# A change to a kernel

A Trainium2 kernel in raw Bass. Each change is traced through the code before it is run; then its result is given, and at the end why.

## The inputs

From the reference program:

~~~python
kernel_name = 'mk_gnn_preln_d1_gnn_r8_7d2c9c'
~~~

The reference program's inputs, by name, type and shape:

~~~text
x: float32 [6250, 128]
src: int32 [100000]
dst: int32 [100000]
edge_type_8: int32 [100000]
node_type_8: int32 [6250]
L0_gnn_Wk: float32 [2, 8, 128, 128]
L0_gnn_Wq: float32 [2, 8, 128, 128]
L0_gnn_Wv: float32 [2, 8, 128, 128]
L0_gnn_Wa: float32 [2, 8, 128, 128]
L0_gnn_pri: float32 [2, 8, 8]
L0_gnn_Watt: float32 [2, 8, 8, 16, 16]
L0_gnn_Wmsg: float32 [2, 8, 8, 16, 16]
L0_gnn_skip: float32 [2, 8]
L0_gnn_ln_g: float32 [2, 128]
L0_gnn_ln_b: float32 [2, 128]
L0_gnn_Wff: float32 [128, 128]
L0_gnn_bff: float32 [128]
~~~

## The kernel

This version passes the check below. Parts that the changes do not touch are left out, as marked.

~~~python
import concourse.bass as bass
from concourse import mybir
from contextlib import ExitStack
F32 = mybir.dt.float32
BF16 = mybir.dt.bfloat16
I32 = mybir.dt.int32
ALU = mybir.AluOpType
ACT = mybir.ActivationFunctionType
AX = mybir.AxisListType
P = 128
N = 6250
E = 100000
D = 128
H = 8
HS = D // H
TN = 8
R = 8
L = 2
NT = 50
NP = NT * P
TT = N // P + TN
AWAY = 1e6
G = 14
GH = G * H
B = 56
U = 3
T = B * G
EP = T * P
Q = 112
K7 = T // Q
W = K7 * P
NB = 16
BIG = 1e30
EPS = 1e-5
NOWHERE = 200
class Signals(dict):
    def __init__(self, sem, stage):
        self.sem, self.stage = sem, stage
# ... lines 39 to 44 left out
def constants(nc, sb, sem, weights):
# ... lines 46 to 55 left out
    c["before"] = sb("before", [P, P])
# ... lines 57 to 63 left out
    with nc.sbuf_tensor("iota_i", [P, P], I32) as iota_i, nc.Block() as block:
        @block.gpsimd
        def _(pool):
            g = nc.gpsimd
            g.memset(c["ones"][:, :], 1.0).then_inc(made, 1)
            g.iota(iota_i[:, :], [[1, P]], base=0, channel_multiplier=0).then_inc(made, 1)
            g.iota(c["number_i"][:, :], [[0, 1]], base=0, channel_multiplier=1).then_inc(made, 1)
            pool.wait_ge(made, 3)
            one = c["ones"]
            g.affine_select(out=c["ident"][:, :], in_=one[:, :], compare_op=ALU.is_equal, fill=0.0, base=0,
                            pattern=[[1, P]], channel_multiplier=-1).then_inc(made, 1)
            g.affine_select(out=c["before"][:, :], in_=one[:, :], compare_op=ALU.is_ge, fill=0.0, base=-1,
                            pattern=[[1, P]], channel_multiplier=-1).then_inc(made, 1)
            g.affine_select(out=c["head_of_feature"][:, :], in_=one[0:H, :], compare_op=ALU.is_ge, fill=0.0,
                            base=0, pattern=[[1, D]], channel_multiplier=-HS).then_inc(made, 1)
            g.affine_select(out=c["tile_mask"][:, :], in_=one[0:GH, 0:G], compare_op=ALU.is_ge, fill=0.0,
                            base=0, pattern=[[-H, G]], channel_multiplier=1).then_inc(made, 1)
            pool.wait_ge(made, 7)
            g.affine_select(out=c["head_of_feature"][:, :], in_=c["head_of_feature"][:, :], compare_op=ALU.is_ge,
                            fill=0.0, base=HS - 1, pattern=[[-1, D]], channel_multiplier=HS).then_inc(made, 1)
            g.affine_select(out=c["tile_mask"][:, :], in_=c["tile_mask"][:, :], compare_op=ALU.is_ge,
                            fill=0.0, base=H - 1, pattern=[[H, G]], channel_multiplier=-1).then_inc(made, 1)
        @block.vector
        def _(dve):
            dve.wait_ge(made, 9)
            nc.vector.tensor_copy(c["number"][:, :], c["number_i"][:, :]).then_inc(copied, 1)
            nc.vector.tensor_copy(c["row"][:, :], iota_i[:, :]).then_inc(copied, 1)
            nc.vector.tensor_copy(c["type_iota"][:, :], iota_i[:, 0:TN]).then_inc(copied, 1)
            nc.vector.tensor_reduce(c["head_of_row"][:, :],
                                    c["ident"][0:GH, 0:GH].rearrange("p (g h) -> p h g", h=H),
                                    axis=AX.X, op=ALU.add).then_inc(copied, 1)
# ... lines 95 to 101 left out
def edge_lists(nc, c, sem, x, ntype, dst, src, etype, edge_dst, edge_key, unsorted, tab, scratch, weights):
    full = E // W
    rest = E - full * W
    EVEN = 96
    s = Signals(sem, "lists")
    with ExitStack() as st:
        sb = lambda n, sh, d=F32: st.enter_context(nc.sbuf_tensor(n, sh, d))
        pb = lambda n, sh: st.enter_context(nc.psum_tensor(n, sh, F32))
# ... lines 110 to 128 left out
            def _(sp):
                whole = N // P
                sp.wait_ge(s["filled"], 1)
                sp.dma_start(type_row[0:whole, :], ntype[0:whole * P].rearrange("(t p) -> t p", p=P)).then_inc(s["kinds_in"], 16)
                sp.dma_start(type_row[whole:whole + 1, 0:N - whole * P], ntype[whole * P:N].rearrange("(o p) -> o p", o=1)).then_inc(s["kinds_in"], 16)
                for to, of in ((dsts, dst), (srcs, src), (rels, etype)):
                    sp.dma_start(to[0:EVEN, :], of[0:EVEN * W].rearrange("(p w) -> p w", w=W)).then_inc(s["loaded"], 16)
                sp.wait_ge(s["filled"], 5)
                for to, of in ((dsts, dst), (srcs, src), (rels, etype)):
                    sp.dma_start(to[EVEN:full, :], of[EVEN * W:full * W].rearrange("(p w) -> p w", w=W)).then_inc(s["loaded"], 16)
                    sp.dma_start(to[full:full + 1, 0:rest], of[full * W:E].rearrange("(p w) -> p w", p=1)).then_inc(s["loaded"], 16)
                sp.wait_ge(s["loaded"], 144)
                sp.dma_start(edge_dst[1:EP + 1].rearrange("(p w) -> p w", w=W), dsts[:, :]).then_inc(s["stored"], 16)
                sp.dma_start(edge_dst[0:1].rearrange("(p w) -> p w", p=1), lead[:, :]).then_inc(s["stored"], 16)
                sp.wait_ge(s["keyed"], 1)
                sp.dma_start(edge_key.rearrange("(p w) -> p w", w=W), srcs[:, :]).then_inc(s["stored"], 16)
                sp.wait_ge(s["stored"], 48)
                sp.dma_start(prev[:, :], edge_dst[0:EP].rearrange("(p w) -> p w", w=W)).then_inc(s["prev_in"], 16)
                sp.dma_start(scratch["q"].rearrange("(p t) d -> p t d", t=NT), blank_q[:, :, :].to_broadcast([P, NT, D])).then_inc(s["stored"], 16)
                sp.wait_ge(s["stored"], 64)
# ... lines 149 to 194 left out
                then(v.tensor_tensor(order["at"][:, :, :], order["run"][:, :, :], order["all"][:, :, :], ALU.subtract))
                then(v.tensor_tensor(order["at"][:, :, :], order["at"][:, :, :], per_kind(shift_), ALU.add))
                then(v.tensor_tensor(flat(order["at"]), flat(order["at"]), ps_before[:, 0:TN * NT], ALU.add))
                then(v.tensor_tensor(order["at"][:, :, :], order["at"][:, :, :], one_of[:, :, :], ALU.mult))
# ... lines 199 to 234 left out
            def _(pe):
                t = nc.tensor
                pe.wait_ge(s["ready"], 1)
                t.transpose(ps_kind[:, 0:NT], type_f[:, :], c["ident"][0:NT, 0:NT]).then_inc(s["pe"], 1)
                pe.wait_ge(s["ready"], 2)
                kinds = one_of[:, :, :].rearrange("p k t -> p (k t)")
                t.matmul(ps_before[:, 0:TN * NT], c["before"][:, :], kinds, start=True, stop=True)
                t.matmul(ps_all[:, 0:TN * NT], c["ones"][:, :], kinds, start=True, stop=True).then_inc(s["pe"], 1)
                pe.wait_ge(s["ready"], 3)
                for i in range(NT):
                    ins = t.matmul(ps_id[:, 0:2 * TT], tab["at_place"][:, i, :], numbers[:, i, :, :].rearrange("p a t -> p (a t)"),
                                   start=i == 0, stop=i == NT - 1)
                ins.then_inc(s["pe"], 1)
                pe.wait_ge(s["filled"], 7)
                pe.wait_ge(s["counted"], 1)
                t.matmul(ps[:, :], count[:, :], one[:, :], start=True, stop=True).then_inc(s["summed"], 1)
            @block.scalar
            def _(act):
                act.wait_ge(s["filled"], 7 + 2 * L)
                with nc.allow_non_contiguous_dma(reason="small weights, once"):
                    for l in range(L):
                        for i, name in enumerate(("Watt", "Wmsg")):
                            for hd in range(H):
                                at = hd % 2 * HS
                                nc.scalar.dma_start(c["bd"][l][i][hd * HS:(hd + 1) * HS, :, at:at + HS],
                                                    weights[name][l, hd].rearrange("r i o -> i r o")).then_inc(c["relations_in"], 16)
                        for hd in range(H):
                            nc.scalar.dma_start(c["pri"][l][hd * HS:(hd + 1) * HS, :],
                                                weights["pri"][l, hd:hd + 1, :].to_broadcast([HS, R])).then_inc(c["relations_in"], 16)
                        nc.scalar.dma_start(c["skip"][l][:, :], weights["skip"][l:l + 1, :].to_broadcast([P, TN])).then_inc(c["relations_in"], 16)
                        nc.scalar.dma_start(c["gain"][l][:, :], weights["ln_g"][l].rearrange("(d o) -> d o", o=1)).then_inc(c["relations_in"], 16)
                        nc.scalar.dma_start(c["shift"][l][:, :], weights["ln_b"][l].rearrange("(d o) -> d o", o=1)).then_inc(c["relations_in"], 16)
                load_linears(nc.scalar, c, weights, 0)
            @block.gpsimd
            def _(pool):
                nc.gpsimd.memset(tab["x"][:, :, :], 0.0)
def edge_sort(nc, c, sem, edge_dst, edge_key, unsorted, slots):
    s = Signals(sem, "sort")
    C1, C2 = 10, 6
    with ExitStack() as st:
        sb = lambda n, sh, d=F32: st.enter_context(nc.sbuf_tensor(f"s_{n}", sh, d))
        dst, key = sb("dst", [P, T], I32), sb("key", [P, T], I32)
        dstf, number = sb("dstf", [P, T]), sb("number", [P, T])
        after, diag, same = sb("after", [P, P]), sb("diag", [P, P]), sb("same", [P, P])
# ... lines 279 to 281 left out
        ps = st.enter_context(nc.psum_tensor("s_ps", [P, P], F32))
        ps1 = st.enter_context(nc.psum_tensor("s_ps1", [P, 1], F32))
# ... lines 284 to 291 left out
            def _(sp):
                with where_unsorted(sp):
                    sp.dma_start(dst[:, :], by_edge(edge_dst[1:EP + 1])).then_inc(s["loaded"], 16)
                    sp.dma_start(key[:, :], by_edge(edge_key)).then_inc(s["loaded"], 16)
                    sp.wait_ge(s["dv"], 1)
                    sp.dma_start(by_node, zero[:, :]).then_inc(s["slots"], 16)
                    sp.wait_ge(s["put"], 16 * T)
                    sp.dma_start(count[:, :], by_node).then_inc(s["loaded"], 16)
                    sp.wait_ge(s["dv"], 4 + T * C1 + 3)
                    sp.dma_start(by_node, run[:, :]).then_inc(s["slots"], 16)
                    sp.wait_ge(s["slots"], 32)
# ... lines 303 to 353 left out
            def _(pe):
                with where_unsorted(pe):
                    with pe.Fori(0, T) as t:
                        pe.wait_ge(s["dv"], t * C1 + 7)
                        nc.tensor.matmul(ps[:, :], c["ones"][:, :], diag[:, :], start=True, stop=True).then_inc(s["pe"], 1)
                    pe.wait_ge(s["dv"], 4 + T * C1 + 1)
                    nc.tensor.matmul(ps1[:, :], c["before"][:, :], run[:, NT - 1:NT], start=True, stop=True).then_inc(s["pe"], 1)
# ... lines 361 to 394 left out
def edge_tables(nc, c, sem, x, edge_dst, edge_key, tab, scratch):
    s = Signals(sem, "tables")
    with ExitStack() as st:
        sb = lambda n, sh, d=F32: st.enter_context(nc.sbuf_tensor(n, sh, d))
# ... lines 399 to 416 left out
        ps_t = [st.enter_context(nc.psum_tensor(f"e_ps_t{u}", [P, K7 + 1, P], F32)) for u in range(2)]
        ps_h = st.enter_context(nc.psum_tensor("e_ps_h", [P, NT], F32))
        ps_s = st.enter_context(nc.psum_tensor("e_ps_s", [P, 256], F32))
        ps_slot = st.enter_context(nc.psum_tensor("e_ps_slot", [P, 512], F32))
        LOADS = 2
        TL = TT // LOADS
        x_in = [s[f"x_in{n}"] for n in range(LOADS)]
        HALF = B // 2
# ... lines 425 to 534 left out
            def _(act):
                act.wait_ge(s["pe"], 3)
                nc.scalar.activation(tiles_of(lo_t[:, :]), ps_t[1][:, 0:K7, 0:Q], ACT.Copy).then_inc(s["lows"], 1)
            @block.tensor
            def _(pe):
                t = nc.tensor
                pe.wait_ge(s["dv"], 7)
                t.matmul(ps_s[0:Q, 0:1], c["before"][0:Q, 0:Q], cid[:, W - 1:W], start=True, stop=True).then_inc(s["pe"], 1)
                for i, a in enumerate((keyf, lo, hi)):
                    pe.wait_ge(s["dv"], (7, 7, 14)[i])
                    for k in range(K7):
                        last = t.transpose(ps_t[i % 2][:, k, 0:Q], a[:, k * P:(k + 1) * P], c["ident"][0:Q, 0:Q])
                    last.then_inc(s["pe"], 1)
                pe.wait_ge(s["filled"], 1)
                t.matmul(ps_h[:, :], zero_b[:, :], zero_b[:, 0:NT], start=True, stop=False)
                def count(b, u):
                    pe.wait_ge(s["hot"], b * 2 + 2)
                    for g in range(G):
                        last = t.matmul(ps_h[:, :], hot_lo[u][:, :, g], hot_hi[u][:, :, g], start=False, stop=False)
                    last.then_inc(s["counted"], 1)
                with pe.Fori(0, HALF) as i:
                    count(i * 2, 0)
                    count(i * 2 + 1, 1)
                t.matmul(ps_h[:, :], zero_b[:, :], zero_b[:, 0:NT], start=False, stop=True).then_inc(s["counted"], 1)
                pe.wait_ge(s["dv"], 16)
                t.matmul(ps_s[:, 64:64 + NT], c["before"][:, :], has[:, :], start=True, stop=True)
                t.matmul(ps_s[:, 128:128 + NT], c["ones"][:, :], has[:, :], start=True, stop=True).then_inc(s["pe"], 1)
                pe.wait_ge(s["slots"], 2)
                for i in range(NT):
                    last = t.matmul(ps_slot[:, 0:2 * TT], tab["at_place"][:, i, :], slots[:, i, :, :].rearrange("p a t -> p (a t)"),
                                    start=i == 0, stop=i == NT - 1)
                last.then_inc(s["pe"], 1)
            @block.gpsimd
            def _(pool):
                g = nc.gpsimd
                g.memset(zero_b[:, :], 0.0).then_inc(s["filled"], 1)
                g.iota(n_i[:, :], [[P, NT]], base=0, channel_multiplier=1).then_inc(s["filled"], 1)
                g.memset(zero_rank[:, :], 0.0).then_inc(s["pads"], 1)
                g.memset(tab["key"][:, T:T + U * G], 0).then_inc(s["pads"], 1)
                for i in range(TT):
                    g.indirect_dma_start(out=tab["x"][:, i, :], out_offset=None, in_=x[:, :], in_offset=bass.IndirectOffsetOnAxis(ap=tab["id"][:, i:i + 1], axis=0),
                                         bounds_check=N - 1, oob_is_err=False).then_inc(x_in[i // TL], 16)
                for n in range(LOADS):
                    pool.wait_ge(x_in[n], 16 * TL)
FLAG_STEPS = (10, 20, 30, 40)
def node_stage(nc, c, s, own, spent, l, tab, scratch, acc, weights, out):
    first, last = l == 0, l == L
    KV, NQ, AG = 3, 3, 4
    ABOUT = 4
    GROUPS = -(-NT // ABOUT)
    HALF_R = R * 2 * HS
# ... lines 586 to 588 left out
        before = l if signals is not ag_in else l - 1
        return 16 * (before * len(range(at % turns, TT, turns)) + times)
    with ExitStack() as st:
        sb = lambda n, sh, d=F32: st.enter_context(nc.sbuf_tensor(f"n{l}_{n}", sh, d))
        pb = lambda n, sh: st.enter_context(nc.psum_tensor(f"n{l}_{n}", sh, F32))
# ... lines 594 to 622 left out
        def over(step):
            for i in range(-10, TT):
                step(i)
        def real(i):
            return 0 <= i < TT
        def pairs(out_):
            return out_[:, 0:2 * P].rearrange("p (a n) -> p a n", a=2)
        with nc.Block(no_gpsimd_drain=True) as block:
            @block.sync
            def _(sp):
                spent.clear(sp)
                def load(to, of, sm):
                    sp.dma_start(to, of).then_inc(sm, 16)
                if not first:
                    a_d = scratch["agg"].rearrange("(t p) d -> p t d", p=P)
                    for k in range(GROUPS):
                        n = min(ABOUT, NT - k * ABOUT)
                        sp.wait_ge(s["agg_a" if k % 2 else "agg_v"], k // 2 + 1)
                        load(a_d[:, k * ABOUT:k * ABOUT + n, :], agg[:, k * ABOUT:k * ABOUT + n, :], s["agg_out"])
                if last:
                    load(gain_in[:, :], weights["ln_g"][l - 2:l - 1, :].to_broadcast([P, D]), s["w_small"])
                    load(shift_in[:, :], weights["ln_b"][l - 2:l - 1, :].to_broadcast([P, D]), s["w_small"])
                    load(bff[:, :], weights["bff"].rearrange("(o d) -> o d", o=1).to_broadcast([P, D]), s["w_small"])
                    load(wff[:, :], weights["Wff"], s["w_small"])
                    load(xr[:, :, :], scratch["rows"].rearrange("(t p) d -> p t d", p=P), s["xr"])
            @block.vector
            def _(dve):
# ... lines 650 to 673 left out
                def kind(i, ahead):
                    four = regs[i // 4 % 3]
                    if ahead and i % 4 == 0:
                        dve.reg_load(four, tab["tile_type"][0:1, i:i + 4])
                    return dve.snap(four[i % 4], min_val=0, max_val=TN - 1)
# ... lines 679 to 759 left out
                def step(i):
                    if last and real(i):
                        result(i)
                    if real(i + 10) and not first:
                        linear_of(i + 10)
                    if real(i + 2) and not last:
                        weights_of(i + 2)
                    if last and real(i + 9):
                        residual(i + 9)
                    if real(i + 8) and not first:
                        gate(i + 8)
                    if last and real(i + 1):
                        biased(i + 1)
                    if real(i) and not last:
                        rows_out(i, 2)
                        rows_out(i, 3)
                    if first and i in FLAG_STEPS:
                        flags(FLAG_STEPS.index(i))
                    if real(i + 8) and not first:
                        mix(i + 8)
                    if real(i + 3) and (i + 3) % 4 == 0:
                        inverses((i + 3) // 4)
                    if real(i + 3) and not first:
                        normalise(i + 3)
                    if real(i + 8):
# ... lines 785 to 791 left out
            def _(act):
# ... lines 793 to 831 left out
                                 wide[:, q, :].rearrange("p (a r f) -> p a r f", a=2, r=R), ACT.Copy).then_inc(s["kv_a"], 1)
                def projected(i):
                    act.wait_ge(s["qkv"], i + 1)
                    if i >= 2:
                        act.wait_ge(s["rel"], i - 1)
                    a.activation(kv_t[i % 2][:, :, :], pairs(ps_out), ACT.Copy).then_inc(s["kv_t"], 1)
                def queries_out(i):
                    if i >= NQ:
                        act.wait_ge(q_put[i % NQ], count(q_put, i, i // NQ))
                    act.wait_ge(s["qkv"], i + 1)
                    a.activation(q_sb[i % NQ][:, :], ps_out[:, 2 * P:3 * P], ACT.Copy).then_inc(s["q_sb"], 1)
                def step(i):
                    if real(i) and not last:
                        rows_out(i, 0)
                        rows_out(i, 1)
                    if real(i + 1) and not last:
                        projected(i + 1)
                        queries_out(i + 1)
                    if real(i + 2):
                        rows_turned(i + 2)
                    if real(i + 4) and (i + 4) % 4 == 0:
                        root((i + 4) // 4)
                    if real(i + 3) and first:
                        normed(i + 3)
                    if real(i + 9) and not first:
                        silu(i + 9)
                    if real(i + 10) and not first:
                        sums_turned(i + 10)
                over(step)
            @block.tensor
            def _(pe):
                t = nc.tensor
                if not first:
                    for k in range(GROUPS):
                        if k >= 4:
                            pe.wait_ge(s["agg_a" if k % 2 else "agg_v"], k // 2 - 1)
                        for g in range(min(ABOUT, NT - k * ABOUT)):
                            at = (k * ABOUT + g) * P
                            ins = t.transpose(wide[:, k % 4, g * P:(g + 1) * P], acc[:, at:at + P], c["ident"][:, :])
                        ins.then_inc(s["sums_t"], 1)
                def turn_sums(i):
                    pe.wait_ge(ag_in[i % AG], count(ag_in, i, i // AG + 1))
                    if i >= 1:
                        pe.wait_ge(s["ag_t"], i)
                    t.transpose(ps_ag[:, 0:P], ag[i % AG][:, :], c["ident"][:, :]).then_inc(s["ag_ps"], 1)
                def linear(i):
                    pe.wait_ge(s["ag_t"], i + 1)
                    pe.wait_ge(s["wa_of"], i + 1)
                    if i >= 1:
                        pe.wait_ge(s["silu"], i)
                    t.matmul(ps_lin[:, 0:D], ag_t[i % 2][:, :], wa[i % 3][:, :], start=True, stop=True).then_inc(s["lin"], 1)
                def turn_rows(i):
                    pe.wait_ge(s["norm"], i + 1)
                    if i >= 1:
                        pe.wait_ge(s["ht"], i)
                    t.transpose(ps_turn[:, 0:P], h[:, i, :], c["ident"][:, :]).then_inc(s["turn"], 1)
                def project(i):
                    pe.wait_ge(s["ht"], i + 1)
                    pe.wait_ge(s["w_of"], i + 1)
                    if i >= 1:
                        pe.wait_ge(s["kv_t"], i)
                        pe.wait_ge(s["q_sb"], i)
                    w = w_of[i % 3]
                    t.matmul(ps_out[:, 0:P], w[:, 0, :], ht[i % 2][:, :], start=True, stop=True)
                    t.matmul(ps_out[:, P:2 * P], w[:, 1, :], ht[i % 2][:, :], start=True, stop=True)
                    t.matmul(ps_out[:, 2 * P:3 * P], ht[i % 2][:, :], w[:, 2, :], start=True, stop=True).then_inc(s["qkv"], 1)
                def relate(i):
                    pe.wait_ge(s["kv_t"], i + 1)
                    if i == 0:
                        pe.wait_ge(s["built"], 1)
                        if not first:
                            pe.wait_ge(s["agg_v"], -(-GROUPS // 2))
                            pe.wait_ge(s["agg_a"], GROUPS // 2)
                    else:
                        pe.wait_ge(s["kv_a"], 2 * i)
                        pe.wait_ge(s["kv_v"], 2 * i)
                    for k in range(2):
                        for q in range(4):
                            at = slice(q * 32, (q + 1) * 32)
                            ins = t.matmul(wide[:, q, k * HALF_R:(k + 1) * HALF_R], kv_t[i % 2][at, k, :],
                                           bd[k][at, :, :].rearrange("p r f -> p (r f)"), start=True, stop=True)
                    ins.then_inc(s["rel"], 1)
                def finish(i):
                    pe.wait_ge(s["ht"], i + 1)
                    if i >= 1:
                        pe.wait_ge(s["y"], i)
                    t.matmul(ps_out[:, 0:D], ht[i % 2][:, :], wff[:, :], start=True, stop=True).then_inc(s["y_ps"], 1)
                def step(i):
                    if real(i) and not last:
                        relate(i)
                    if real(i + 1) and not last:
                        project(i + 1)
                    if real(i + 9) and not first:
                        linear(i + 9)
                    if real(i + 2):
                        turn_rows(i + 2)
                    if real(i + 10) and not first:
                        turn_sums(i + 10)
                    if real(i + 1) and last:
                        finish(i + 1)
                over(step)
            @block.gpsimd
            def _(pool):
                g = nc.gpsimd
                at = lambda ap, i: bass.IndirectOffsetOnAxis(ap=ap[:, i:i + 1], axis=0)
                def gather(i):
                    if i == 0:
                        pool.wait_ge(s["blank"], AG)
                        pool.wait_ge(s["agg_out"], 16 * GROUPS)
                    if i >= AG:
                        pool.wait_ge(s["ag_ps"], i - AG + 1)
                    g.indirect_dma_start(out=ag[i % AG][:, :], out_offset=None, in_=scratch["agg"][:, :], in_offset=at(tab["slot"], i),
                                         bounds_check=NP - 1, oob_is_err=False).then_inc(ag_in[i % AG], 16)
                def put_q(i):
                    pool.wait_ge(s["q_sb"], i + 1)
                    g.indirect_dma_start(out=scratch["q"][:, :], out_offset=at(tab["slot"], i), in_=q_sb[i % NQ][:, :], in_offset=None,
                                         bounds_check=NP - 1, oob_is_err=False).then_inc(q_put[i % NQ], 16)
                def put_kv(i):
                    pool.wait_ge(s["kv_a"], 2 * i + 2)
                    pool.wait_ge(s["kv_v"], 2 * i + 2)
                    g.indirect_dma_start(out=scratch["kv"].rearrange("(n r) d -> n (r d)", r=R), out_offset=at(tab["id"], i),
                                         in_=kv[i % KV][:, :, :, :].rearrange("p r a d -> p (r a d)"), in_offset=None,
                                         bounds_check=N - 1, oob_is_err=False).then_inc(kv_put[i % KV], 16)
                def put_out(i):
                    pool.wait_ge(s["y"], i + 1)
                    g.indirect_dma_start(out=out[:, :], out_offset=at(tab["id"], i), in_=y[i % NQ][:, :], in_offset=None,
                                         bounds_check=N - 1, oob_is_err=False).then_inc(q_put[i % NQ], 16)
                if not first:
                    for i in range(AG - 1):
                        gather(i)
                def step(i):
                    if real(i + 9 + AG) and not first:
                        gather(i + 9 + AG)
                    if real(i):
                        if last:
                            put_out(i)
                        else:
                            put_kv(i)
                    if real(i + 1) and not last:
                        put_q(i + 1)
                over(step)
                for u in range(NQ):
                    pool.wait_ge(q_put[u], count(q_put, u, len(range(u, TT, NQ))))
                if not last:
                    for u in range(KV):
                        pool.wait_ge(kv_put[u], count(kv_put, u, len(range(u, TT, KV))))
FOUR = 4
SIZES = (G,) * (B - 1) + (14,)
BATCHES = len(SIZES)
FIRST = tuple(sum(SIZES[:b]) for b in range(BATCHES + 1))
FOURS = tuple(tuple(range(g, min(g + FOUR, n)) for g in range(0, n, FOUR)) for n in SIZES)
GROUP = tuple(sum(len(fours) for fours in FOURS[:b]) for b in range(BATCHES + 1))
UNTIL = tuple(FIRST[b] + four[-1] + 1 for b in range(BATCHES) for four in FOURS[b])
def edge_stage(nc, c, s, rows_in, spent, l, tab, scratch, acc, weights):
    q_in = [s[f"q_in{u}"] for u in range(2)]
    ranks_in = [s[f"ranks_in{u}"] for u in range(2)]
    EARLY = 8
    with ExitStack() as st:
        sb = lambda n, sh, d=F32: st.enter_context(nc.sbuf_tensor(f"g{l}_{n}", sh, d))
        pb = lambda n, sh: st.enter_context(nc.psum_tensor(f"g{l}_{n}", sh, F32))
        rows = [sb(f"rows{j}", [P, G, 2 * D]) for j in range(U)]
        qw = [sb(f"qw{u}", [P, G, D]) for u in range(2)]
        rank_row = sb("rank_row", [P, G * P], BF16)
        hot_t = [sb(f"hot_t{u}", [P, G, P]) for u in range(2)]
        hot = [sb(f"hot{j}", [P, G, P]) for j in range(U)]
        score = sb("score", [P, G, H])
        top, shifted, exp_t, total, alpha = (sb(n, [GH, P]) for n in ("top", "shifted", "exp_t", "total", "alpha"))
        ends = sb("ends", [GH, 4, G])
        tops, sums_of = sb("tops", [H, T + 1]), sb("sums_of", [H, T + 1])
        before, joint, coeff, add = (sb(n, [H, G]) for n in ("before", "joint", "coeff", "add"))
        below, grown, part, share = (sb(n, [H, 2, G]) for n in ("below", "grown", "part", "share"))
        whole = sb("whole", [H, G])
        seam = sb("seam", [GH, P + 1], BF16)
        same = sb("same", [GH, P + 1], BF16)
        scale = [sb(f"scale{u}", [P, 2, G]) for u in range(2)]
        gained = [sb(f"gained{u}", [P, FOUR]) for u in range(2)]
        ps_q = [pb(f"ps_q{u}", [P, FOUR, D]) for u in range(2)]
        ps_hot = [pb(f"ps_hot{u}", [P, FOUR, P]) for u in range(2)]
        ps_sum = [pb(f"ps_sum{u}", [P, FOUR, P]) for u in range(2)]
        ps_a, ps_b = pb("ps_a", [P, 512]), pb("ps_b", [P, 512])
        score_t, ends_ps = ps_a[0:GH, 0:P], ps_a[0:H, P:P + 4 * G]
        fwd, upto, number_ps = ps_a[0:GH, 2 * P:3 * P], ps_a[0:GH, 3 * P:4 * P], ps_a[:, 2 * P - 1:2 * P]
        inverse = fwd
        alpha_ps, scale_ps = ps_b[:, 0:GH], ps_b[:, P:P + 2 * G]
        first_top, last_top, first_sum, last_sum = (ends_ps[:, n * G:(n + 1) * G] for n in range(4))
        def over(body, more):
            for b in range(BATCHES + more):
                body(b)
        def in_flight(b):
            return tuple(b - n if 0 <= b - n < BATCHES else None for n in range(3))
        def loaded(b, late):
            return 16 * sum(max(n - EARLY, 0) if late else min(n, EARLY) for n in SIZES[b % U:b + 1:U])
        def windows(engine, regs, b, g):
            if g % 4 == 0:
                at = FIRST[b] // G * NB + FIRST[b] % G + g
                engine.reg_load(regs, tab["w0"][0:1, at:at + 4])
            return engine.snap(regs[g % 4], min_val=0, max_val=N)
        with nc.Block(no_gpsimd_drain=True) as block:
            @block.sync
            def _(sp):
                spent.clear(sp)
                regs = [sp.alloc_register(f"sp_window{l}_{k}") for k in range(4)]
                def ranks(b):
                    of = scratch["rank16"][FIRST[b] * P:FIRST[b + 1] * P].rearrange("(o w) -> o w", o=1)
                    sp.dma_start(rank_row[:, 0:SIZES[b] * P], of.to_broadcast([P, SIZES[b] * P])).then_inc(ranks_in[b % 2], 16)
                def batch(b):
                    if b >= 2:
                        sp.wait_ge(s["spread"], GROUP[b - 1])
                    for g in range(SIZES[b]):
                        w = windows(sp, regs, b, g)
                        sp.dma_start(qw[b % 2][:, g, :], scratch["q"][bass.ds(w, P), :]).then_inc(q_in[b % 2], 16)
                    if b + 1 < BATCHES:
                        sp.wait_ge(s["hot_t"], b + 1)
                        ranks(b + 1)
                ranks(0)
                load_linears(sp, c, weights, l + 1)
                over(batch, 0)
                sp.wait_ge(c["w_in"], 16 * (3 + 4 * min(l + 1, L - 1) + (l + 1) // L))
            @block.gpsimd
            def _(pool):
                g_ = nc.gpsimd
                def batch(b):
                    for g in range(SIZES[b]):
                        if g % FOUR == 0 and b >= U:
                            pool.wait_ge(s["sums"], GROUP[b - U] + g // FOUR + 1)
                        at = FIRST[b] + g
                        if at > 0:
                            g_.drain()
                        g_.indirect_dma_start(out=rows[b % U][:, g, :], out_offset=None, in_=scratch["kv"][:, :],
                                              in_offset=bass.IndirectOffsetOnAxis(ap=tab["key"][:, at:at + 1], axis=0)).then_inc(rows_in[2 * (b % U) + (g >= EARLY)], 16)
                over(batch, 0)
            @block.vector
            def _(dve):
                v = nc.vector
                def one_hot(b):
                    n = SIZES[b]
                    dve.wait_ge(ranks_in[b % 2], 16 * (b // 2 + 1))
                    if b >= 2:
                        dve.wait_ge(s["spread"], GROUP[b - 1])
                        dve.wait_ge(s["turned_ps"], GROUP[b - 1])
                    v.tensor_tensor(hot_t[b % 2][:, 0:n, :].rearrange("p g e -> p (g e)"), rank_row[:, 0:n * P], number_ps.to_broadcast([P, n * P]),
                                    ALU.is_equal).then_inc(s["hot_t"], 1)
                def products(b, k):
                    four = FOURS[b][k]
                    if k == 0:
                        dve.wait_ge(rows_in[2 * (b % U)], loaded(b, False))
                    if k * FOUR == EARLY:
                        dve.wait_ge(rows_in[2 * (b % U) + 1], loaded(b, True))
                    half = rows[b % U][:, four[0]:four[-1] + 1, 0:D]
                    dve.wait_ge(s["spread"], GROUP[b] + k + 1)
                    v.tensor_tensor(half, half, ps_q[(GROUP[b] + k) % 2][:, 0:len(four), :], ALU.mult).then_inc(s["prod"], 1)
                def scores(b):
                    n = SIZES[b]
                    dve.wait_ge(s["prod"], GROUP[b + 1])
                    v.reduce_sum(score[:, 0:n, :], rows[b % U][:, 0:n, 0:D].rearrange("p g (h d) -> p g h d", h=H),
                                 axis=AX.X).then_inc(s["score"], 1)
                def of_tiles(a, rows_):
                    return c["tile_mask"][0:rows_, :].rearrange("p (o g) -> p o g", o=1).to_broadcast([rows_, 2, G]), \
                        a[0:rows_, 0:P:P - 1].rearrange("p (a o) -> p a o", o=1).to_broadcast([rows_, 2, G])
                def own_maxima(b):
                    m = SIZES[b] * H
                    dve.wait_ge(s["score_t"], b + 1)
                    dve.wait_ge(s["flags"], 2 * b + 2)
                    v.tensor_tensor_scan(fwd[0:m, :], seam[0:m, 0:P], score_t[0:m, :], -BIG, ALU.add, ALU.max).then_inc(s["chain"], 1)
                    dve.wait_ge(s["chain"], b * CHAIN + 1)
                    v.tensor_tensor_scan(top[0:m, ::-1], seam[0:m, 1:P + 1][:, ::-1], fwd[0:m, ::-1], -BIG, ALU.add, ALU.max).then_inc(s["chain"], 1)
                    dve.wait_ge(s["chain"], b * CHAIN + 2)
                    v.tensor_tensor(shifted[0:m, :], score_t[0:m, :], top[0:m, :], ALU.subtract).then_inc(s["shifted"], 1)
                    mask, two = of_tiles(top, m)
                    v.tensor_tensor(ends[0:m, 0:2, :], mask, two, ALU.mult).then_inc(s["ends"], 1)
                def own_shares(b):
                    m = SIZES[b] * H
                    dve.wait_ge(s["exp_t"], b + 1)
                    v.tensor_tensor_scan(upto[0:m, :], same[0:m, 0:P], exp_t[0:m, :], 0.0, ALU.mult, ALU.add).then_inc(s["chain"], 1)
                    dve.wait_ge(s["chain"], b * CHAIN + 3)
                    v.tensor_tensor_scan(total[0:m, ::-1], seam[0:m, 1:P + 1][:, ::-1], upto[0:m, ::-1], -BIG, ALU.add, ALU.max).then_inc(s["chain"], 1)
                    dve.wait_ge(s["chain"], b * CHAIN + 4)
                    mask, two = of_tiles(total, m)
                    v.tensor_tensor(ends[0:m, 2:4, :], mask, two, ALU.mult).then_inc(s["ends"], 1)
                    v.reciprocal(inverse[0:m, :], total[0:m, :]).then_inc(s["chain"], 1)
                    dve.wait_ge(s["chain"], b * CHAIN + 5)
                    v.tensor_tensor(alpha[0:m, :], exp_t[0:m, :], inverse[0:m, :], ALU.mult).then_inc(s["alpha"], 1)
                def joined_tops(b):
                    at, n = FIRST[b], SIZES[b]
                    dve.wait_ge(s["ends_ps"], b + 1)
                    v.tensor_tensor_scan(tops[:, at + 1:at + 1 + n], tab["pass"][:, at:at + n], last_top[:, 0:n],
                                         tops[:, at:at + 1], ALU.add, ALU.max).then_inc(s["chain"], 1)
                    dve.wait_ge(s["chain"], b * CHAIN + 6)
                    v.tensor_tensor(before[:, 0:n], tops[:, at:at + n], tab["new"][:, at:at + n], ALU.add).then_inc(s["chain"], 1)
                    dve.wait_ge(s["chain"], b * CHAIN + 7)
                    v.tensor_tensor(joint[:, 0:n], before[:, 0:n], first_top[:, 0:n], ALU.max).then_inc(s["chain"], 1)
                    dve.wait_ge(s["chain"], b * CHAIN + 8)
                    v.tensor_tensor(below[:, 1, 0:n], first_top[:, 0:n], joint[:, 0:n], ALU.subtract).then_inc(s["below"], 1)
                    v.tensor_tensor(below[:, 0, 0:n], before[:, 0:n], joint[:, 0:n], ALU.subtract).then_inc(s["below"], 1)
                def joined_sums(b):
                    at, n = FIRST[b], SIZES[b]
                    dve.wait_ge(s["grown"], b + 1)
                    v.scalar_tensor_tensor(out=coeff[:, 0:n], in0=tab["pass"][:, at:at + n], scalar=0.0, in1=grown[:, 0, 0:n], op0=ALU.is_equal, op1=ALU.mult).then_inc(s["chain"], 1)
                    v.scalar_tensor_tensor(out=add[:, 0:n], in0=tab["pass"][:, at:at + n], scalar=0.0, in1=grown[:, 1, 0:n], op0=ALU.is_lt, op1=ALU.max).then_inc(s["chain"], 1)
                    v.tensor_tensor(part[:, 1, 0:n], grown[:, 1, 0:n], first_sum[:, 0:n], ALU.mult).then_inc(s["chain"], 1)
                    dve.wait_ge(s["chain"], b * CHAIN + 10)
                    v.tensor_tensor(add[:, 0:n], add[:, 0:n], last_sum[:, 0:n], ALU.mult).then_inc(s["chain"], 1)
                    dve.wait_ge(s["chain"], b * CHAIN + 12)
                    v.tensor_tensor_scan(sums_of[:, at + 1:at + 1 + n], coeff[:, 0:n], add[:, 0:n], sums_of[:, at:at + 1],
                                         ALU.mult, ALU.add).then_inc(s["chain"], 1)
                    dve.wait_ge(s["chain"], b * CHAIN + 13)
                    v.tensor_tensor(part[:, 0, 0:n], grown[:, 0, 0:n], sums_of[:, at:at + n], ALU.mult).then_inc(s["chain"], 1)
                    dve.wait_ge(s["chain"], b * CHAIN + 14)
                    v.tensor_tensor(whole[:, 0:n], part[:, 0, 0:n], part[:, 1, 0:n], ALU.add).then_inc(s["chain"], 1)
                    dve.wait_ge(s["chain"], b * CHAIN + 15)
                    v.reciprocal(whole[:, 0:n], whole[:, 0:n]).then_inc(s["chain"], 1)
                    dve.wait_ge(s["chain"], b * CHAIN + 16)
                    v.tensor_tensor(share[:, :, 0:n], part[:, :, 0:n], whole[:, 0:n].rearrange("p (o g) -> p o g", o=1).to_broadcast([H, 2, n]),
                                    ALU.mult).then_inc(s["share"], 1)
                def gains(b, k):
                    four, q = FOURS[b][k], GROUP[b] + k
                    dve.wait_ge(s["scale_sb"], b + 1)
                    dve.wait_ge(s["sums"], q + 1)
                    if q >= 2:
                        dve.wait_ge(s["joined"], UNTIL[q - 2])
                    v.tensor_tensor(gained[q % 2][:, 0:len(four)], ps_sum[q % 2][:, 0:len(four), 0], scale[b % 2][:, 1, four[0]:four[-1] + 1],
                                    ALU.mult).then_inc(s["gained"], 1)
                def messages(b):
                    n = SIZES[b]
                    dve.wait_ge(s["alpha_ps"], b + 1)
                    half = rows[b % U][:, 0:n, D:2 * D].rearrange("p g (h d) -> p g h d", h=H)
                    v.tensor_tensor(half, half, alpha_ps[:, 0:n * H].rearrange("p (g h o) -> p g h o", h=H, o=1).to_broadcast([P, n, H, HS]),
                                    ALU.mult).then_inc(s["message"], 1)
                def step(b):
                    new, mid, old = in_flight(b)
                    has = lambda batch, k: batch is not None and k < len(FOURS[batch])
                    if has(new, 0):
                        products(new, 0)
                    if mid is not None:
                        own_maxima(mid)
                    if has(old, 0):
                        gains(old, 0)
                    if has(new, 1):
                        products(new, 1)
                    if b + 1 < BATCHES:
                        one_hot(b + 1)
                    if mid is not None:
                        own_shares(mid)
                    if has(old, 1):
                        gains(old, 1)
                    if has(new, 2):
                        products(new, 2)
                    if mid is not None:
                        joined_tops(mid)
                    if has(new, 3):
                        products(new, 3)
                    if has(old, 2):
                        gains(old, 2)
                    if mid is not None:
                        messages(mid)
                        joined_sums(mid)
                    if has(old, 3):
                        gains(old, 3)
                    if new is not None:
                        scores(new)
                v.memset(acc[:, :], 0.0).then_inc(s["zeroed"], 1)
                v.memset(tops[:, 0:1], -BIG).then_inc(s["zeroed"], 1)
                v.memset(sums_of[:, 0:1], 0.0).then_inc(s["zeroed"], 1)
                v.tensor_copy(number_ps, c["number"][:, :]).then_inc(s["zeroed"], 1)
                dve.wait_ge(s["zeroed"], 4)
                one_hot(0)
                over(step, 2)
            @block.scalar
            def _(act):
                a = nc.scalar
                regs = [act.alloc_register(f"act_window{l}_{k}") for k in range(4)]
                def means(b, k):
                    q = GROUP[b] + k
                    for n, g in enumerate(FOURS[b][k]):
                        w, tile = windows(act, regs, b, g), FIRST[b] + g
                        if n == 0:
                            act.wait_ge(s["gained"], q + 1)
                        if tile == 0:
                            act.wait_ge(s["zeroed"], 4)
                        else:
                            act.wait_ge(s["copied"], tile)
                        a.activation(acc[:, bass.ds(w + 1, P - 1)], ps_sum[q % 2][:, n, 1:P], ACT.Copy).then_inc(s["copied"], 1)
                        if tile > 0:
                            act.wait_ge(s["joined"], tile)
                        at = acc[:, bass.ds(w, 1)]
                        a.activation(at, at, ACT.Identity, scale=scale[b % 2][:, 0, g:g + 1], bias=gained[q % 2][:, n:n + 1]).then_inc(s["joined"], 1)
                def turned(b, k):
                    four, q = FOURS[b][k], GROUP[b] + k
                    act.wait_ge(s["turned_ps"], q + 1)
                    a.activation(hot[b % U][:, four[0]:four[-1] + 1, :], ps_hot[q % 2][:, 0:len(four), :], ACT.Copy).then_inc(s["turned"], 1)
                def flags(b):
                    m, first = SIZES[b] * H, FIRST[b] % G * H
                    if b >= 1:
                        act.wait_ge(s["alpha"], b)
                    of_batch = tab["seam"][first:first + m, FIRST[b] // G, :]
                    a.activation(seam[0:m, :], of_batch, ACT.Copy).then_inc(s["flags"], 1)
                    a.activation(same[0:m, :], of_batch, ACT.Relu, bias=c["ones"][first:first + m, 0:1]).then_inc(s["flags"], 1)
                def step(b):
                    new, mid, old = in_flight(b)
                    has = lambda batch, k: batch is not None and k < len(FOURS[batch])
                    if mid is not None:
                        act.wait_ge(s["shifted"], mid + 1)
                        a.activation(exp_t[0:SIZES[mid] * H, :], shifted[0:SIZES[mid] * H, :], ACT.Exp).then_inc(s["exp_t"], 1)
                    if has(old, 0):
                        means(old, 0)
                    if has(new, 0):
                        turned(new, 0)
                    if has(old, 1):
                        means(old, 1)
                    if mid is not None:
                        act.wait_ge(s["below"], 2 * mid + 2)
                        a.activation(grown[:, :, 0:SIZES[mid]], below[:, :, 0:SIZES[mid]], ACT.Exp).then_inc(s["grown"], 1)
                    if has(new, 1):
                        turned(new, 1)
                    if has(old, 2):
                        means(old, 2)
                    if has(new, 2):
                        turned(new, 2)
                    if mid is not None:
                        act.wait_ge(s["scale_ps"], mid + 1)
                        a.activation(scale[mid % 2][:, :, 0:SIZES[mid]], scale_ps[:, 0:2 * SIZES[mid]].rearrange("p (a g) -> p a g", a=2), ACT.Copy).then_inc(s["scale_sb"], 1)
                    if has(old, 3):
                        means(old, 3)
                    if has(new, 3):
                        turned(new, 3)
                    if new is not None:
                        flags(new)
                over(step, 2)
                act.wait_ge(s["joined"], T)
            @block.tensor
            def _(pe):
                t = nc.tensor
                def sums(b, k):
                    q = GROUP[b] + k
                    if k == 0:
                        pe.wait_ge(s["message"], b + 1)
                        pe.wait_ge(s["turned"], GROUP[b + 1])
                    if q >= 2:
                        pe.wait_ge(s["joined"], UNTIL[q - 2])
                    for n, g in enumerate(FOURS[b][k]):
                        ins = t.matmul(ps_sum[q % 2][:, n, :], rows[b % U][:, g, D:2 * D], hot[b % U][:, g, :], start=True, stop=True)
                    ins.then_inc(s["sums"], 1)
                def turn(b, k):
                    q = GROUP[b] + k
                    if q >= 2:
                        pe.wait_ge(s["turned"], q - 1)
                    for n, g in enumerate(FOURS[b][k]):
                        ins = t.transpose(ps_hot[q % 2][:, n, :], hot_t[b % 2][:, g, :], c["ident"][:, :])
                    ins.then_inc(s["turned_ps"], 1)
                def spread(b, k):
                    q = GROUP[b] + k
                    if k == 0:
                        pe.wait_ge(q_in[b % 2], 16 * sum(SIZES[b % 2:b + 1:2]))
                        pe.wait_ge(s["hot_t"], b + 1)
                    if q >= 2:
                        pe.wait_ge(s["prod"], q - 1)
                    for n, g in enumerate(FOURS[b][k]):
                        ins = t.matmul(ps_q[q % 2][:, n, :], hot_t[b % 2][:, g, :], qw[b % 2][:, g, :], start=True, stop=True)
                    ins.then_inc(s["spread"], 1)
                def step(b):
                    new, mid, old = in_flight(b)
                    has = lambda batch, k: batch is not None and k < len(FOURS[batch])
                    for k in range(2):
                        if has(new, k):
                            spread(new, k)
                    if mid is not None:
                        m = SIZES[mid] * H
                        pe.wait_ge(s["score"], mid + 1)
                        t.transpose(score_t[0:m, :], score[:, 0:SIZES[mid], :].rearrange("p g h -> p (g h)"), c["ident"][:, :]).then_inc(s["score_t"], 1)
                    if has(old, 0):
                        sums(old, 0)
                    if has(new, 0):
                        turn(new, 0)
                    if has(new, 2):
                        spread(new, 2)
                    if has(old, 1):
                        sums(old, 1)
                    if has(new, 1):
                        turn(new, 1)
                    if mid is not None:
                        pe.wait_ge(s["ends"], 2 * mid + 2)
                        pe.wait_ge(s["alpha"], mid + 1)
                        t.matmul(ends_ps, c["head_of_row"][0:m, :], ends[0:m, :, :].rearrange("p a g -> p (a g)"), start=True, stop=True).then_inc(s["ends_ps"], 1)
                        t.transpose(alpha_ps[:, 0:m], alpha[0:m, :], c["ident"][0:m, 0:m]).then_inc(s["alpha_ps"], 1)
                    if has(new, 3):
                        spread(new, 3)
                    if has(old, 2):
                        sums(old, 2)
                    if has(new, 2):
                        turn(new, 2)
                    if has(old, 3):
                        sums(old, 3)
                    if has(new, 3):
                        turn(new, 3)
                    if mid is not None:
                        pe.wait_ge(s["share"], mid + 1)
                        t.matmul(scale_ps[:, 0:2 * SIZES[mid]], c["head_of_feature"][:, :], share[:, :, 0:SIZES[mid]], start=True, stop=True).then_inc(s["scale_ps"], 1)
                over(step, 2)
CHAIN = 16
def gnn(nc: bass.Bass, x, src, dst, edge_type_8, node_type_8, Wk, Wq, Wv, Wa, pri, Watt, Wmsg, skip, ln_g, ln_b,
        Wff, bff, out):
    weights = dict(Wk=Wk, Wq=Wq, Wv=Wv, Wa=Wa, pri=pri, Watt=Watt, Wmsg=Wmsg, skip=skip, ln_g=ln_g, ln_b=ln_b,
                   Wff=Wff, bff=bff)
    dram = lambda n, sh, d=F32: nc.dram_tensor(n, sh, d, kind="Internal").ap()
    edge_dst, edge_key = dram("edge_dst", [EP + 1], I32), dram("edge_key", [EP], I32)
    scratch = dict(w0=dram("window_starts", [B * NB], I32), agg=dram("node_agg", [NP, D]), rank16=dram("edge_rank16", [EP + G * P], BF16), new=dram("tile_new", [T], BF16),
                   pas=dram("tile_pass", [T], BF16), rows=dram("node_rows", [TT * P, D]),
                   q=dram("node_q", [NP, D]), kv=dram("node_kv", [N * R, 2 * D]))
    with ExitStack() as st:
        sb = lambda n, s, d=F32: st.enter_context(nc.sbuf_tensor(n, s, d))
        sem = lambda n: st.enter_context(nc.semaphore(n))
        c = constants(nc, sb, sem, weights)
        tab = dict(key=sb("edge_key_sb", [P, T + U * G], I32), tile_type=sb("tile_type", [1, TT], I32),
                   seam=sb("seam_flags", [GH, B, P + 1], BF16),
                   w0=sb("window_starts_sb", [1, B * NB], I32), new=sb("tile_new_sb", [H, T], BF16),
                   id=sb("node_id", [P, TT], I32), slot=sb("node_slot", [P, TT], I32), type=sb("node_type", [P, TT, TN], BF16))
        tab["pass"] = sb("tile_pass_sb", [H, T], BF16)
        unsorted = sb("unsorted", [1, 1], I32)
        tab["h"] = sb("node_h", [P, TT, D])
        early = ExitStack()
        tab["x"] = early.enter_context(nc.sbuf_tensor("node_x", [P, TT, D], F32))
        tab["ranks"] = early.enter_context(nc.sbuf_tensor("tile_ranks", [GH, B, P], BF16))
        places = ExitStack()
        tab["row_b"] = places.enter_context(nc.sbuf_tensor("row_b", [P, P], BF16))
        tab["at_place"] = places.enter_context(nc.sbuf_tensor("at_place", [P, NT, P], BF16))
        tab["in_tile"] = places.enter_context(nc.sbuf_tensor("in_tile", [P, NT, TT], BF16))
        edge_lists(nc, c, sem, x, node_type_8, dst, src, edge_type_8, edge_dst, edge_key, unsorted, tab, scratch, weights)
        edge_sort(nc, c, sem, edge_dst, edge_key, unsorted, dram("dst_slots", [NP, 1]))
        edge_tables(nc, c, sem, x, edge_dst, edge_key, tab, scratch)
        places.close()
        own = lambda name, count: [sem(f"{name}{k}") for k in range(count)]
        put = dict(kv_put=own("nodes_kv_put", 3), q_put=own("nodes_q_put", 3), ag_in=own("nodes_ag_in", 4))
        nodes, edges = Signals(sem, "nodes"), Signals(sem, "edges")
        acc = None
        for l in range(L):
            node_stage(nc, c, nodes, put, edges, l, tab, scratch, acc, weights, out)
            if l == 0:
                early.close()
                acc = sb("acc", [P, NP])
            edge_stage(nc, c, edges, own(f"edges{l}_rows_in", 2 * U), nodes, l, tab, scratch, acc, weights)
        node_stage(nc, c, nodes, put, edges, L, tab, scratch, acc, weights, out)
_INS = ["x", "src", "dst", "edge_type_8", "node_type_8"] + ["L0_gnn_" + n for n in (
    "Wk", "Wq", "Wv", "Wa", "pri", "Watt", "Wmsg", "skip", "ln_g", "ln_b", "Wff", "bff")]
def kernel(**inputs):
    import numpy as _np
    import concourse.bacc as _bacc
    from concourse.bass_utils import run_bass_kernel_spmd as _run
    nc = _bacc.Bacc("TRN2", target_bir_lowering=False, num_devices=1)
    arrays, args = {}, []
    for name in _INS:
        a = _np.ascontiguousarray(inputs[name])
        arrays[f"in_{name}"] = a
        args.append(nc.dram_tensor(f"in_{name}", a.shape, mybir.dt.from_np(a.dtype), kind="ExternalInput").ap())
    out = nc.dram_tensor("out_nodes", (N, D), F32, kind="ExternalOutput").ap()
    gnn(nc, *args, out)
    r = _run(nc, [arrays], core_ids=[0])
    return r.results[0]["out_nodes"]
~~~

## The check

Each version is built for the chip and then run in the instruction-level simulator with its race detector on. The run must end, and the outputs must be finite and agree with the reference within bounds. A version can fail by a data race, a semaphore race, a deadlock, NaN or inf, wrong values, a read of memory that it has not written, or a refusal by the build. The simulator fills memory that was never written with NaN and refuses most reads of bytes that still belong to an earlier tile.

## Change 1, to the kernel above

~~~diff
--- before.py
+++ after.py
@@ -989,6 +989,7 @@
     with ExitStack() as st:
         sb = lambda n, sh, d=F32: st.enter_context(nc.sbuf_tensor(f"g{l}_{n}", sh, d))
         pb = lambda n, sh: st.enter_context(nc.psum_tensor(f"g{l}_{n}", sh, F32))
+        between = sb("between", [1, T], mybir.dt.uint8)
         rows = [sb(f"rows{j}", [P, G, 2 * D]) for j in range(U)]
         qw = [sb(f"qw{u}", [P, G, D]) for u in range(2)]
         rank_row = sb("rank_row", [P, G * P], BF16)
@@ -1055,8 +1056,7 @@
                         if g % FOUR == 0 and b >= U:
                             pool.wait_ge(s["sums"], GROUP[b - U] + g // FOUR + 1)
                         at = FIRST[b] + g
-                        if at > 0:
-                            g_.drain()
+                        g_.memset(between[0:1, at:at + 1], 0)
                         g_.indirect_dma_start(out=rows[b % U][:, g, :], out_offset=None, in_=scratch["kv"][:, :],
                                               in_offset=bass.IndirectOffsetOnAxis(ap=tab["key"][:, at:at + 1], axis=0)).then_inc(rows_in[2 * (b % U) + (g >= EARLY)], 16)
                 over(batch, 0)
~~~

### Trace

1. The diff, hunk by hunk.
- Hunk 1: new SBUF tensor `between`, shape `[1, T]` = [1, 784], uint8, allocated first in `edge_stage`, named `g{l}_between`. It shifts every later SBUF address of the stage.
- Hunk 2: the `g_.drain()` before each gather with `at > 0` goes. A GpSimd `memset(between[0:1, at:at + 1], 0)` with no increment stands before every gather. It touches the Pool queue, `rows`, `rows_in`, `tab["key"]`.

2. Index range. `SIZES` is 56 batches of 14, so `FIRST[b] = 14b`. `at` runs 0 (b=0, g=0), 13, 14 (b=1), 397 (b=28, g=5), up to 55·14+13 = 783. `T = 56·14 = 784`, so the last byte is in bounds.

3. Operand legality and alignment. GpSimd writes SBUF, partition 0, one byte. The Trainium skill, "SBUF — State Buffer", states that an operand starts at a multiple of its element size and that a 1-byte dtype may start anywhere, so odd `at` is legal. 784 = 16·49 is a multiple of 4, so the fp32 tensors after it stay element-aligned even without padding. Growth is 784 bytes per partition; the total cannot be formed because the constants are left out. `node_stage` allocations are also left out.

4. Does a memset race with another access to `between`? Each of the 784 memsets writes its own byte. No instruction reads `between`, so unwritten bytes are never read. In layer 1 the tensor is a new allocation over bytes that `node_stage` used.
- Could memset 0 overtake the last users of those bytes? `node_stage` ends its Pool stream with waits on `q_put` and `kv_put`, then leaves its `nc.Block(no_gpsimd_drain=True)`.
- Gather 0 already writes `rows[0]` at this same queue position, with no wait and no drain (`at > 0` excluded it). So whatever orders entry to the block also orders memset 0.
- The block's entry and exit code is builder code and is not printed.

5. End of the block. The last memset (at = 783) carries no semaphore and `no_gpsimd_drain=True` skips a Pool drain. The next `node_stage` reuses those bytes. Could a new owner's write meet an unfinished memset? The memset stands ahead of gather 783 on the Pool queue, and that gather's completion is awaited by `products(55, 2)` through `rows_in[2*(55%3)+1] = rows_in[3]`. Queue order is dispatch order, and no wait names the memset's completion. The Trainium skill does not say whether a DMA's completion implies that of an earlier Pool memset. This stays an open risk, not a shown fault.

6. What went with the drain: no `wait_ge` line, but the draining of the Pool engine between gathers. Buffer reuse is checked without it.
- Overwrite of `rows[b % U]`: at b=3, g=0 Pool waits `sums >= GROUP[0]+0+1 = 1`; at g=12 it waits for 4. At b=55, g=12 it waits for 208+3+1 = 212, below the final 224.
- `sums(b, 0)` waits `message >= b+1`, and `messages(b)` waits `alpha_ps`, which derives from `score_t`, `scores(b)` and `prod >= GROUP[b+1]`. So the DVE's use of both halves precedes the `sums` increments, and each increment covers the PE's read of its four tiles. These waits are unchanged.
- Gathers in flight write disjoint columns `rows[.][:, g, :]`; the last group holds tiles 12 and 13 only.

7. Can a `rows_in` wait be met by the wrong increments? The Trainium skill, "DMA: Bandwidth & Descriptors", warns that DMAs sharing a semaphore can fill each other's count.
- `rows_in[0]` takes g=0..7 of b=0: 128, equal to `loaded(0, False)`. `rows_in[1]` takes g=8..13: 96, equal to `loaded(0, True)`. Each wait is the full total issued so far.
- At b=3 the waits are 256 and 192. The next increments on `rows_in[0]` come from b=3, g=0, behind `sums >= 1`, which follows `products(0, 0)` and its wait for 128.
- For `rows_in[1]`, b=3, g=8 waits `sums >= 3`, after `products(0, 2)` passed 96. No later gather contributes early, with or without the drain.

8. Index reads and progress. `tab["key"]` and `scratch["kv"]` are written in earlier blocks and only read here. The memset waits on nothing, so no cycle appears. More gathers may be in flight: at most 42 (b=0..2) before the first `sums` wait. The descriptor carveout could limit this, but no printed line gives a count that overflows it.

9. Weighing. No certain fault was found. Reuse of `rows` is closed by `pool.wait_ge(s["sums"], ...)`, and the counts by `loaded`. The riskiest new access is the unsignalled memset into `between`. Within the block it is closed by the disjoint slice `at:at + 1`. At the block's edges it rests on unprinted builder code, where a reported data race with the next owner of those bytes is possible. The forecast is a pass.

Verdict before the run: it passes the check (chance of passing: 77 in 100).

### Result

The version failed with a data race.

~~~text
RaceCondition: Single-core race (core 0)
WRITE(n1_stats0) without proper synchronization with prior op WRITE(g0_between) which is Pool instruction #188, but this WRITE is only synchronized with Pool instructions through #75.
Prior Instruction I-10718 :  PL Memset out=[dt.uint8@g0_between_set:[[784, 1], [1, 1]]] mode=Const constant=0 
Current Instruction I-36101 : DVE BNStats wait:S[nodes_mix]>=1 out=[dt.float32@n1_stats0_set:[[6, 128], [1, 6]]] in=[dt.float32@node_h_set:[[7168, 128], [1, 128]]]  update:S[nodes_stats]++1
~~~

## Trying a fix

Step 5 found this fault. The next owner is n1_stats0, written by DVE BNStats; the prior g0_between memset is Pool #188, while that write knows Pool only through #75. Every memset must be counted, and Pool must wait before leaving the block, which protects every later owner.

~~~diff
--- before.py
+++ after.py
@@ -1057,8 +1057,9 @@
                             pool.wait_ge(s["sums"], GROUP[b - U] + g // FOUR + 1)
                         at = FIRST[b] + g
-                        g_.memset(between[0:1, at:at + 1], 0)
+                        g_.memset(between[0:1, at:at + 1], 0).then_inc(s["between"], 1)
                         g_.indirect_dma_start(out=rows[b % U][:, g, :], out_offset=None, in_=scratch["kv"][:, :],
                                               in_offset=bass.IndirectOffsetOnAxis(ap=tab["key"][:, at:at + 1], axis=0)).then_inc(rows_in[2 * (b % U) + (g >= EARLY)], 16)
                 over(batch, 0)
+                pool.wait_ge(s["between"], T)
             @block.vector
             def _(dve):
~~~

All 784 memsets increment once, and the final wait is for T = 784, so Pool leaves only after their writes. The kernel already carries Pool's put_q waits across the block edge to SP's reads of scratch["q"]. One more semaphore is needed, and its reset likely comes with spent.clear in the next stage. Those left-out details and a second race in layer 1 are the remaining risks; a pass is likely. Chance of passing: 87 in 100.

The patched version passed the check.

The run confirms that the counted memsets and Pool's closing wait remove the reported race, in a simulator run and not on a chip. The patch cures the fault and keeps the change whole; it gives up only Pool leaving the block before its memsets complete. "Every memset must be counted" is not shown: the memsets share one queue and partition 0, and one increment on the last was not tried. The reset through `spent.clear` rests on left-out lines.

## Why change 1 failed

The deciding rule follows from the message read with the code. The DVE awaited every gather through `rows_in`, yet its write was not ordered after the memset. For the race detector, a DMA's completion does not by itself count as completion of an earlier Pool compute instruction. Before the change, the gathers at this position were protected by their own `rows_in` increments.

On a chip no semaphore orders the two writes of the failing version, and a late zero byte would corrupt a statistic. Whether Pool's later descriptor generation orders the memset in practice is not shown here (not run).

The trace in hindsight. Step 5 found the pair: "no wait names the memset's completion", with the next `node_stage` reusing the bytes. It then parked this as "an open risk, not a shown fault". Step 9 attributed the matter to "unprinted builder code" and forecast a pass.

That forecast needed block exit or the gather's `rows_in` increment to cover an unsignalled Pool write. The message denies both for the check. Step 5 had itself noted the skipped drain, and `rows_in` counts only the DMA. `between` is allocated first in a closing `ExitStack`, so reuse of its bytes by the next stage's tensors was to be expected.

Step 5 also looked only at `at` = 783. All 784 memsets were unsignalled, and the reported one is likely an early one. The patched version bears the step's concern out: the memset's own count, awaited before Pool leaves the block, was enough to pass. The counts in steps 2, 6 and 7 hold on recount.

To carry over. When a change adds a GpSimd compute write without an increment to a stage-local tensor in a block opened with `no_gpsimd_drain=True`, look for something that orders the next owner's access after that instruction's completion, such as a wait on its own increment before the block is left. For the race detector a following DMA's semaphore does not by itself supply this order, and where nothing else does, the forecast is a race with the next owner.
